# A change to a kernel

A Trainium2 kernel in raw Bass. Each change is traced through the code before it is run; then its result is given, and at the end why.

## The inputs

From the reference program:

~~~python
kernel_name = 'mk_seq_postln_d4_jaxref_r8_6eb67b'
~~~

The reference program's inputs, by name, type and shape:

~~~text
L0_attn_x: float32 [16, 256, 128]
L0_attn_Wq: float32 [128, 128]
L0_attn_bq: float32 [128]
L0_attn_Wk: float32 [128, 128]
L0_attn_bk: float32 [128]
L0_attn_Wv: float32 [128, 128]
L0_attn_bv: float32 [128]
L0_attn_Wo: float32 [128, 128]
L0_attn_bo: float32 [128]
L0_ffn_router_w: float32 [128, 8]
L0_ffn_w1: float32 [8, 128, 512]
L0_ffn_b1: float32 [8, 512]
L0_ffn_w2: float32 [8, 512, 128]
L0_ffn_b2: float32 [8, 128]
L1_attn_W: float32 [384, 128]
L1_attn_b: float32 [384]
L1_ffn_W_r: float32 [128, 128]
L1_ffn_W_k: float32 [128, 128]
L1_ffn_W_v: float32 [128, 128]
L1_ffn_mu_r: float32 [128]
L1_ffn_mu_k: float32 [128]
L2_attn_Wq: float32 [128, 128]
L2_attn_Wk: float32 [128, 128]
L2_attn_Wv: float32 [128, 128]
L2_attn_Wo: float32 [128, 128]
L2_ffn_W_r: float32 [128, 128]
L2_ffn_W_k: float32 [128, 128]
L2_ffn_W_v: float32 [128, 128]
L2_ffn_mu_r: float32 [128]
L2_ffn_mu_k: float32 [128]
L3_attn_W_q: float32 [128, 64]
L3_attn_W_k: float32 [128, 64]
L3_attn_W_v: float32 [128, 64]
L3_attn_W_o: float32 [64, 128]
L3_ffn_gate_w: float32 [16, 128]
L3_ffn_w1: float32 [16, 128, 512]
L3_ffn_w2: float32 [16, 512, 128]
~~~

## The kernel

This version passes the check below. Parts that the changes do not touch are left out, as marked.

~~~python
from contextlib import ExitStack
import numpy as np
import concourse.bass as bass
from concourse import mybir
P = 128
D = 128
SEQS = 16
S = 256
TILES = SEQS * S // P
HEADS = 16
DH = D // HEADS
SLOTS = 4
EPS = 1e-5
E0 = 8
# ... lines 15 to 19 left out
E3 = 16
CAP3 = 320
HIDE = -1e30
RW = D + 4
SPARE = SLOTS * 4 * P
# ... lines 25 to 35 left out
class Seq:
    def __init__(self, n, slot, least, turn):
        self.n, self.slot, self.least, self.turn = n, slot, least, turn
    def back(self, k):
        return self.n - (k if isinstance(self.n, int) else min(k, self.least))
def sweep(eng, lags, step, n=SEQS, lead=0):
    def peeled(s):
        step(lambda k: Seq(s - k, (s - k) % SLOTS, s - k, (s - k) // SLOTS) if 0 <= s - k < n else None)
    first = lags - 1 + lead
    full = n - first
    for s in range(first):
        peeled(s)
    with eng.Fori(0, full // SLOTS) as i:
        for c in range(SLOTS):
            s0 = first + c
            step(lambda k: Seq(SLOTS * i + (s0 - k), (s0 - k) % SLOTS, s0 - k,
                               i + (s0 - k) // SLOTS))
    for s in range(first + full // SLOTS * SLOTS, n + lags - 1):
        peeled(s)
# ... lines 55 to 58 left out
        self.res, self.res_sb = slots("res", [P, 2, D]), sem("res_sb" + name)
# ... lines 60 to 63 left out
        self.ln_x = sem("ln_x" + name)
def behind(at, k):
    return lambda i: at(i + k)
def wait(eng, sem, n):
    if isinstance(n, int) and n <= 0:
        return
    eng.wait_ge(sem, n)
def wait_apart(eng, sem, n, passed):
    wait(eng, sem, n)
    eng.sem_inc(passed, 1)
def post_norm_stack(nc, x, mats, cols, rows, router0, pack0,
                    w_l3, wo_l3, gate, pack3, out):
    with ExitStack() as ctx:
        def sb(name, shape, dt=F32, at=ctx):
            return at.enter_context(nc.sbuf_tensor(name, shape, dt))
        def sem(name):
            return ctx.enter_context(nc.semaphore(name))
        xg = sb("xg", [P, TILES, D])
# ... lines 82 to 88 left out
        ident = sb("ident", [P, P])
# ... lines 90 to 92 left out
        half_id = sb("half_id", [P, 2, P], BF16)
        hide_k = sb("hide_k", [P, 2, P], BF16)
# ... lines 95 to 101 stand in the diff
        res, res_sb, ln_x = every.res, every.res_sb, every.ln_x
        zero_col = sb("zero_col", [P, 1])
        xr = [sb(f"xr{i}", [P, 2, 2, RW]) for i in range(SLOTS)]
        xrt = [sb(f"xrt{i}", [P, S]) for i in range(2)]
        EM = max(E0, E3)
        NG = GROUPS0 + 1
        LD = 64
        rw0 = sb("rw0", [P, E0])
        rw3 = sb("rw3", [P, E3])
# ... lines 111 to 115 left out
        base3 = sb("base3", [P, 2, E3])
# ... lines 117 to 124 left out
        lg = [sb(f"lg{i}", [P, 2, EM]) for i in range(2)]
# ... lines 126 to 157 left out
        p0 = psum("p0", [P, 512])
        p1 = psum("p1", [P, 512])
        pt = psum("pt", [P, 2, 512])
        pm = psum("pm", [P, 2, 512])
        po = psum("po", [P, 2, 512])
        passed = sem("passed")
# ... lines 164 to 171 left out
        x_loaded = [sem(f"x_loaded{i}") for i in range(SLOTS)]
        xt_ps = sem("xt_ps")
        xt_sb = sem("xt_sb")
# ... lines 175 to 199 left out
        xb_sb = sem("xb_sb")
        W_IN = 16 * 8
# ... lines 202 to 208 stand in the diff
            return wm[:, MATS.index(name), :]
        def col(name):
# ... lines 211 to 213 left out
        def load_x(sp, q, done, normed):
            if normed == "mixed":
                wait_apart(sp, mixed.ln_x, 2 * (q.n + 1), passed)
            else:
                if normed:
                    wait_apart(sp, ln_x, 2 * (normed - SEQS + q.n + 1), passed)
                else:
                    sp.wait_ge(x_first, 16)
# ... lines 222 to 232 stand in the diff
        def norm_stats(dve, q, done, of=None):
            of = of or every
            dve.wait_ge(of.res_sb, done + q.n + 1)
            for t in range(2):
                nc.vector.bn_stats(of.st[q.slot][:, t, :], of.res[q.slot][:, t, :]).then_inc(of.ln_st, 1)
            for t in range(2):
                wait_apart(dve, of.ln_st, 2 * (done + q.n) + 1 + t, passed)
                nc.vector.bn_aggr(of.mv[q.slot][:, t, :], of.st[q.slot][:, t, :]).then_inc(of.ln_mv, 1)
        def norm_rstd(pool, q, done, of=None):
            of = of or every
            wait_apart(pool, of.ln_mv, 2 * (done + q.n + 1), passed)
            nc.gpsimd.tensor_scalar(of.ve[q.slot][:, :, :], of.mv[q.slot][:, :, 1:2], EPS, None,
                                    ALU.add).then_inc(of.ln_ve, 1)
# ... lines 246 to 256 stand in the diff
        T0 = 4
        V0 = T0 + 1
        assert (V0 + 4) % 8 == 1
        def heads_sync(sp, a, g, n, routed):
            def step(at):
                if (q := at(0)):
                    load_x(sp, q, g, n)
# ... lines 264 to 269 left out
                if (q := at(1)):
# ... lines 271 to 273 left out
                    wait_apart(sp, ts_ps, 16 * (a + q.back(3)), passed)
                    sp.dma_start(qs[q.slot][MAX_AT::DH, :, :].rearrange("r h k -> r (h k)"),
                                 zt[:, 0:S // 2].bitcast(BF16)).then_inc(stacked[q.slot], 16)
                    for part in range(3):
                        wait_apart(sp, parts_sb, 3 * (a + q.n) + part + 1, passed)
                        for r, of in enumerate(PAIRS):
                            for i, stack in enumerate((qs, ks)):
                                if of[i] == part:
                                    sp.dma_start(stack[q.slot][r::DH, :, :].rearrange("r h k -> r (h k)"),
                                                 parts[q.slot % 2][:, part, i, :]).then_inc(stacked[q.slot], 16)
                if routed and (q := at(6)):
                    wait_apart(sp, ln_x, 2 * (n + q.n + 1), passed)
# ... lines 286 to 292 stand in the diff
                last = nc.tensor.matmul(dst[HALF * of_pair:HALF * of_pair + HALF], left[:, of_pair::2], right,
                                        start=first, stop=True, skip_group_check=not first)
            return last
        def heads_tensor(pe, a, g, causal, layer, routed):
            def half(stack, q, g, at_head):
                return stack[q.slot][HALF * g:HALF * g + HALF, at_head, :]
            def scores(qt, jt, qm, jm, u):
# ... lines 300 to 303 left out
                if qt:
                    pe.wait_ge(stacked[qt.slot], SPLITS * (a // SLOTS + qt.turn + 1))
                    pe.wait_ge(mrows[qt.slot], 32 * (a // SLOTS + qt.turn + 1))
                    wait(pe, e_sb, 16 * (a + qt.n) + 2 * jt + u - 1)
                if qm:
                    if jm == 0:
                        pe.wait_ge(stacked[qm.slot], SPLITS * (a // SLOTS + qm.turn + 1))
# ... lines 311 to 370 left out
            def between(at, j, u):
# ... lines 372 to 387 left out
                if (j, u) == (1, 1) and (q := at(3)):
# ... lines 389 to 392 left out
                    wait_apart(pe, m_parts, 4 * (a + q.n + 1), passed)
# ... lines 394 to 405 left out
                if routed and (j, u) == (3, 1) and (q := at(6)):
# ... lines 407 to 409 left out
                        pe.wait_ge(mt_sb, a + at(3).n + 1)
                    if at(5):
# ... lines 412 to 418 stand in the diff
                if (j, u) == (4, 0) and (q := at(5)):
                    pe.wait_ge(ont_sb, a + q.n + 1)
                    if at(0):
                        pe.wait_ge(parts_sb, 3 * (a + at(0).n + 1))
                    for t in range(2):
                        last = pe.matmul(p1[:, S + t * P:S + t * P + P], ont[q.slot % 2][:, t * P:t * P + P],
                                         mat(f"o{layer}"), start=True, stop=True)
                    last.then_inc(y_ps, 1)
                if routed and (j, u) == (4, 1) and (q := at(7)):
                    if at(6):
                        pe.wait_ge(xrt_sb, at(6).n + 1)
                    ranks_tensor(pe, q, 0, E0, p0[:, S:S + 2 * E0])
                if routed and (j, u) == (5, 1) and (q := at(6)):
                    pe.wait_ge(xrt_sb, q.n + 1)
                    wait(pe, lg_sb, q.n)
                    if at(0):
                        pe.wait_ge(parts_sb, 3 * (a + at(0).n + 1))
                    if at(5):
                        pe.wait_ge(res_sb, n_of(layer) + at(5).n + 1)
# ... lines 438 to 466 left out
            def step(at):
                for j in range(8):
                    for u in range(2):
                        scores(at(3) if j >= T0 else at(4), (j - T0) % 8, at(2) if j >= M0 else at(3), (j - M0) % 8, u)
                        between(at, j, u)
                    if (q := at(3) if j >= V0 else at(4)):
                        times_v(q, (j - V0) % 8)
# ... lines 474 to 476 left out
        def heads_scalar(act, a, g, causal, routed):
# ... lines 478 to 485 left out
            def step(at):
                for j in range(8):
                    if j in (1, V0) and (q := at(4)):
                        part = slice(0, 2) if j == 1 else slice(2, 4)
# ... lines 490 to 503 left out
                    if 1 <= j <= 3 and (q := at(0)):
# ... lines 505 to 510 left out
                        to = parts[q.slot % 2][:, j - 1, :, :]
# ... lines 512 to 528 left out
        def heads_vector(dve, a, n, causal, layer, routed):
# ... lines 530 to 554 left out
            def step(at):
                for j in range(8):
# ... lines 557 to 583 left out
                    if j == 6 and (q := at(4)):
# ... lines 585 to 595 left out
                        for t, bank in ((0, p0), (1, p1)):
                            dve.wait_ge(o_rc2, 2 * (a + q.n) + t + 1)
                            o = bank[:, :].rearrange("p (h d) -> p h d", d=32)
# ... lines 599 to 601 left out
                                                    ALU.mult).then_inc(o_nrm, 1)
                    if j == 5 and (q := at(5)):
# ... lines 604 to 612 stand in the diff
                            put(dve, q, 0, E0, 2, base0, p0[:, S:S + 2 * E0], j + 5)
            sweep(dve, 9 if routed else 6, step, lead=SLOTS if routed else 0)
        def heads_pool(pool, a, n, layer, routed):
            for i in range(SLOTS):
                nc.gpsimd.memset(qs[i][:, :, :].rearrange("p h k -> p (h k)").bitcast(F32), 0.0).then_inc(stack_zero, 1)
            def step(at):
                if routed and (q := at(8)):
                    wait_apart(pool, place_sb, q.n + 1, passed)
                    number(pool, q, 0, xr[q.slot][:, :, :, D:D + 1])
                    scatter(pool, q, 0, xr[q.slot][:, 0], xs0)
                if layer == 0 and (q := at(3)):
# ... lines 624 to 626 left out
                    wait(pool, res_sb, q.back(3))
# ... lines 628 to 636 left out
        pt0, pt1, pm0, pm1, po0, po1 = (b[:, i, :] for b in (pt, pm, po) for i in range(2))
# ... lines 638 to 740 left out
        with ExitStack() as mem:
            mix = [sb(f"mix{i}", [P, 2, S], F32, mem) for i in range(2)]
            before = [sb(f"before{i}", [P, 2, S], F32, mem) for i in range(2)]
# ... lines 744 to 774 left out
            def step(at):
                if (q := at(0)):
                    copy_xt(act, q, g)
                    act.wait_ge(xt_sb, g + q.n + 1)
                    wait(act, mix_sb, 2 * (a + q.back(1)))
                    for c in range(2):
                        nc.scalar.mul(before[q.slot % 2][:, c, :], xt[q.slot][:, 0:S],
                                      omu[:, 2 * layer - 2 + c:2 * layer - 1 + c]).then_inc(before_sb, 1)
                at = behind(at, 1)
                if (q := at(1)):
                    act.wait_ge(r_ps, a + q.n + 1)
                    nc.scalar.activation(rs[q.slot][:, :, :], p1[:, 0:S].rearrange("p (t d) -> p t d", t=2),
                                         ACT.Sigmoid).then_inc(r_sb, 1)
                    act.wait_ge(k_ps, a + q.n + 1)
                    wait(act, ka_sb, a + q.back(1))
                    nc.scalar.activation(kr[q.slot % 2][:, :], pt0[:, 0:S], ACT.Relu).then_inc(kr_sb, 1)
            sweep(act, 5, step)
        def mixing_vector(dve, a, g, n, layer):
            def step(at):
# ... lines 794 to 804 left out
                if (q := at(2)):
# ... lines 806 to 810 left out
                    nc.vector.tensor_tensor(res[q.slot][:, :, :], gv[s][:, :, :], xg[:, bass.ds(2 * q.n, 2), :],
                                            ALU.add).then_inc(res_sb, 1)
                    norm_stats(dve, q, n)
            sweep(dve, 5, step)
        def mixing_pool(pool, a, n):
            def step(at):
                at = behind(at, 1)
                if (q := at(1)):
                    s = q.slot % 2
                    pool.wait_ge(kr_sb, a + q.n + 1)
                    wait(pool, vf_ps, a + q.back(1))
                    nc.gpsimd.tensor_tensor(ka[s][:, :], kr[s][:, :], kr[s][:, :], ALU.mult).then_inc(ka_sb, 1)
# ... lines 823 to 833 stand in the diff
            lowt = [sb(f"lowt{i}", [LD, S], F32, mem) for i in range(2)]
            low = [sb(f"low{i}", [P, S], F32, mem) for i in range(2)]
            elt = [sb(f"elt{i}", [LD, S], F32, mem) for i in range(2)]
            el = [sb(f"el{i}", [P, S], F32, mem) for i in range(2)]
            tok = [sb(f"tok{i}", [P, 2, 2, LD], F32, mem) for i in range(SLOTS)]
            am = [sb(f"am{i}", [P, 3, P], F32, mem) for i in range(2)]
            zq = [sb(f"zq{i}", [P, 2, LD], F32, mem) for i in range(2)]
            den = [sb(f"den{i}", [P, 2], F32, mem) for i in range(2)]
            den2 = [sb(f"den2_{i}", [P, 2], F32, mem) for i in range(2)]
# ... lines 843 to 868 stand in the diff
                    pe.wait_ge(vt3_sb, q.n + 1)
                    wait(pe, am_sb, 2 * q.n)
                    pe.matmul(pt1[:, 0:S], vt3[s][:, 0:P], qt3[s][:, :], start=True, stop=True)
# ... lines 872 to 877 stand in the diff
                    pe.matmul(pm0[:, LD:2 * LD], upto[:, 0, :], k1, start=False, stop=True).then_inc(z3_ps, 1)
                if (q := at(2)):
                    pe.wait_ge(o3_sb, q.n + 1)
                    wait(pe, ot3_sb, q.n)
# ... lines 882 to 894 stand in the diff
                        last = pe.matmul(pt0[:, t * P:t * P + P], xq[:, t * P:t * P + P],
                                         wl[:, 0:2, :].rearrange("p a b -> p (a b)"), start=True, stop=True)
                    last.then_inc(tok_ps, 1)
# ... lines 898 to 969 stand in the diff
                        last = nc.vector.tensor_tensor(res[q.slot][:, t:t + 1, :],
                                                       bank[:, t * P:t * P + P].unsqueeze(1),
# ... lines 972 to 984 stand in the diff
                    load_x(sp, q, g, n)
            sweep(sp, lags, step)
        xs0 = nc.dram_tensor("sorted0", (E0 * ROOM0 + 8 * S, RW), F32).ap()
        yd0 = nc.dram_tensor("result0", (SPARE + 2 * SEQS * S, D), F32).ap()
        xs3 = nc.dram_tensor("sorted3", (E3 * CAP3 + SEQS * S, RW), F32).ap()
        yd3 = nc.dram_tensor("result3", (SPARE + SEQS * S, D), F32).ap()
        DUMP = E3 * CAP3
        lg_ps, lg_sb, seen_sb, top_sb, topi_sb, topf_sb = (sem(s) for s in (
            "lg_ps", "lg_sb", "seen_sb", "top_sb", "topi_sb", "topf_sb"))
        oh_sb, sel_sb, rank_ps, rank_sb, pick_sb, pl_sb = (sem(s) for s in (
            "oh_sb", "sel_sb", "rank_ps", "rank_sb", "pick_sb", "pl_sb"))
        gap_sb, eg_sb, wt_sb, place_sb = (sem(s) for s in (
# ... lines 997 to 1029 stand in the diff
                for t in range(2):
                    nc.vector.max(top[s][:, t, :], lg[s][:, t, 0:E]).then_inc(top_sb, 1)
            elif part == 2:
                for t in range(2):
                    wait_apart(dve, top_sb, 2 * k + 1 + t, passed)
                    nc.vector.max_index(topi[s][:, t, :], top[s][:, t, :], lg[s][:, t, 0:E]).then_inc(topi_sb, 1)
            elif part == 3:
# ... lines 1037 to 1055 left out
        def put(dve, q, a, E, choices, base, bank, part):
# ... lines 1057 to 1101 left out
            else:
# ... lines 1103 to 1111 left out
                elif part == 3:
                    dve.wait_ge(rank_sb, k + 1)
                    dve.wait_ge(pick_sb, 2 * SEQS + q.n + 1)
                    nc.vector.tensor_reduce(both, pick[s][:, :, :, 0:E], AX.X, ALU.add).then_inc(pl_sb, 1)
# ... lines 1116 to 1127 left out
                elif part == 6:
                    dve.wait_ge(wt_sb, w0 + 6)
                    nc.vector.tensor_tensor(pl[s][:, 3, :], lost, keep, ALU.mult).then_inc(wt_sb, 1)
                elif part == 7:
                    dve.wait_ge(wt_sb, w0 + 7)
                    wait(dve, scattered[q.slot], 64 * (SEQS // SLOTS) + 32 * q.turn)
                    nc.vector.tensor_tensor(place[q.slot][:, 0, :], pl[s][:, 3, :], dump[:, of_seq],
# ... lines 1135 to 1149 stand in the diff
            wait(pe, rank_sb, a + q.n)
            s, before = sel[q.slot], seen[q.slot][:, 0:E]
            pe.matmul(bank[:, 0:E], upto16[:, :], s[:, 0, 0:E], start=True, stop=False)
            pe.matmul(bank[:, 0:E], ones16[:, :], before, start=False, stop=True)
            pe.matmul(bank[:, E:2 * E], upto16[:, :], s[:, 1, 0:E], start=True, stop=False)
            pe.matmul(bank[:, E:2 * E], ones16[:, :], s[:, 0, 0:E], start=False, stop=False)
            pe.matmul(bank[:, E:2 * E], ones16[:, :], before, start=False, stop=True).then_inc(rank_ps, 1)
        def exp_gaps(act, q, a, E):
            s = q.slot % 2
            act.wait_ge(gap_sb, 2 * (a + q.n + 1))
            nc.scalar.activation(eg[s][:, :, 0:E], gap[s][:, :, 0:E], ACT.Exp).then_inc(eg_sb, 1)
        numbered = sem("numbered")
        def number(pool, q, a, ids):
            nc.gpsimd.tensor_scalar(ids, ids, float(SLOTS * S), None, ALU.add).then_inc(numbered, 1)
            wait_apart(pool, numbered, a + q.n + 1, passed)
        def scatter(pool, q, i, tile, rows):
            for t in range(2):
                pool.indirect_dma_start(
# ... lines 1168 to 1180 stand in the diff
        grp_i = sb("grp_i", [P, E0], I32)
        grp = sb("grp", [P, E0])
        cum = sb("cum", [P, E0])
        past = sb("past", [P, NG, E0])
        spent = sb("spent", [P, NG, E0])
# ... lines 1186 to 1194 left out
        def list_tensor(pe):
            pe.wait_ge(seen_sb, SEQS + 1)
            pe.wait_ge(lg_sb, SEQS)
            pe.matmul(p1[:, 0:E0], ones16[:, :], seen[0][:, 0:E0], start=True, stop=True).then_inc(count_ps, 1)
        def list_vector(dve):
            done = [0]
# ... lines 1201 to 1264 left out
            def step(at):
                if (q := at(1)) and (first or not (isinstance(q.n, int) and q.n < SLOTS)):
                    e = sp.value_load(g_exp[0:1, bass.ds(q.n, 1)], min_val=0, max_val=E0 - 1) if first else q.n
                    wait_apart(sp, yt_sb, a + q.back(3), passed)
                    load_weights(q.slot, e)
                if (q := at(0)):
                    if first:
                        r = sp.value_load(g_off[0:1, bass.ds(q.n, 1)], min_val=0, max_val=E0 * ROOM0 + 7 * S)
                    else:
                        r = q.n * CAP3
                    wait_apart(sp, to_row_sb, a + q.back(3), passed)
                    sp.dma_start(xe[q.slot][:, 0:2, :], rows_in[bass.ds(r, 2 * P), :].rearrange("(t p) d -> p t d", p=P)
                                 ).then_inc(rows_in_sb[q.slot], 16)
                    if not first:
                        sp.dma_start(xe[q.slot][0:T - 2 * P, 2, :], rows_in[bass.ds(r + 2 * P, T - 2 * P), :]
                                     ).then_inc(rows_in_sb[q.slot], 16)
# ... lines 1281 to 1313 left out
            def step(at):
                if (q := at(1)):
                    wait(act, yt_ps, a + q.back(1))
                    for c in range(FC):
                        act.wait_ge(he_ps, 4 * (a + q.n) + c + 1)
                        nc.scalar.activation(he[q.slot % 2][:, c, 0:T], hb[c][:, 0:T], ACT.Gelu_apprx_tanh,
                                             bias=we[q.slot][:, B1_AT + c:B1_AT + c + 1] if biased else zero_col[:, :]
                                             ).then_inc(he_sb, 1)
# ... lines 1322 to 1354 left out
        part = [sb(f"part{i}", [P, 2, D]) for i in range(2)]
# ... lines 1356 to 1362 left out
            def step(at):
                if (q := at(3)):
                    pool.wait_ge(to_row_sb, a + q.n + 1)
                    wait_apart(pool, ye_sb, a + q.n + 1, passed)
                    for i, m in pieces(T):
                        pool.indirect_dma_start(
                            out=rows, out_offset=bass.IndirectOffsetOnAxis(ap=to_row[q.slot][0:m, i:i + 1], axis=0),
                            in_=ye[q.slot][0:m, i, :], in_offset=None).then_inc(grp_out[q.slot], 16)
# ... lines 1371 to 1374 left out
            def step(at):
                if (q := at(0)):
                    wait_apart(sp, mixed.res_sb, a + q.back(3), passed)
                    for c in range(choices):
                        sp.dma_start(yr[q.slot][:, :, c, :],
                                     rows[bass.ds(SPARE + c * SEQS * S + q.n * S, S), :].rearrange("(t p) d -> p t d", p=P)
                                     ).then_inc(gathered[q.slot], 16)
                then(at)
            sweep(sp, lags, step)
        def combine_pool(pool, a, then=None):
            def step(at):
                if then:
                    then(behind(at, 6))
                if (q := at(3)):
                    norm_rstd(pool, q, a, mixed)
            sweep(pool, 12 if then else 5, step)
        def combine_vector(dve, a, choices, got, then=None):
# ... lines 1392 to 1432 left out
        N = SEQS
# ... lines 1434 to 1436 left out
        def _(sp):
# ... lines 1438 to 1440 left out
            sp.dma_start(row1[:, :], rows).then_inc(w_in, 16)
            sp.dma_start(rw0[:, :], router0).then_inc(w_in, 16)
            sp.dma_start(rw3[:, :], gate).then_inc(w_in, 16)
            sp.dma_start(wl[:, :, :], w_l3.rearrange("p (m d) -> p m d", d=LD)).then_inc(w_in, 16)
            for t in range(2):
                sp.dma_start(wo[t * LD:t * LD + LD, :], wo_l3).then_inc(w_in, 16)
            sp.dma_start(xg[:, 2 * FIRST:, :], x[2 * FIRST:].rearrange("t p d -> p t d")).then_inc(x_in, 16)
            heads_sync(sp, 0, 0, 0, True)
            sp.wait_ge(consts, CONSTS)
            sp.dma_start(xs0[E0 * ROOM0:E0 * ROOM0 + 8 * S, :].rearrange("(e p r) d -> p e (r d)", p=P, e=8),
                         zt[:, 0:2 * RW].unsqueeze(1).to_broadcast([P, 8, 2 * RW])).then_inc(zeroed, 16)
            list_sync(sp)
            experts_sync(sp, 0, True)
            sp.dma_start(xs3[0:E3 * CAP3, :].rearrange("n d -> (n d)").rearrange("(e p k) -> p e k", p=P, e=E3),
                         zt[:, :].unsqueeze(1).to_broadcast([P, E3, CAP3 * RW // P])).then_inc(zeroed, 16)
            sp.dma_start(yd3[SPARE:SPARE + SEQS * S, :].rearrange("n d -> (n d)").rearrange("(e p k) -> p e k", p=P, e=SEQS),
                         zt[:, 0:2 * D].unsqueeze(1).to_broadcast([P, SEQS, 2 * D])).then_inc(zeroed, 16)
            load_x_combined(sp, N)
# ... lines 1459 to 1466 stand in the diff
        def _(pe):
            pe.wait_ge(w_in, W_IN)
            pe.wait_ge(consts, CONSTS)
            pe.wait_ge(consts_v, CONSTS_V)
            pe.matmul(po0[:, 0:3 * D], ones[0:1, :], row1[:, :], start=True, stop=True)
            by_half(po1[:, 0:2], ident[:, :], cv[:, 0:2]).then_inc(rows_ps, 1)
# ... lines 1473 to 1475 left out
            experts_tensor(pe, 0, S, NG)
            single_tensor(pe, N, N)
# ... lines 1478 to 1485 stand in the diff
            heads_scalar(act, 0, 0, False, True)
            experts_scalar(act, 0, S, NG, True)
            single_scalar(act, N)
# ... lines 1489 to 1496 stand in the diff
            for i in range(SLOTS):
                nc.vector.memset(va[i][:, :, :, DH:DH + 1], 1.0).then_inc(consts_v, 1)
                nc.vector.memset(va[i][:, :, :, DH + 1:], 0.0).then_inc(consts_v, 1)
                nc.vector.memset(xt[i][:, 0:1], 0.0).then_inc(consts_v, 1)
            dve.wait_ge(consts, 2)
            nc.vector.tensor_scalar(minus_id[:, :], ident16[:, :], -1.0, None, ALU.mult).then_inc(consts_v, 1)
            nc.vector.tensor_reduce(max_row[:, :], ident[:, :].rearrange("p (g r) -> p g r", g=2)[:, :, MAX_AT:MAX_AT + 3 * DH:DH],
# ... lines 1504 to 1517 left out
            for i in range(len(ROWS)):
                nc.vector.tensor_copy(rowb[:, i, :], po0[:, i * D:i * D + D]).then_inc(rows_sb, 1)
# ... lines 1520 to 1525 left out
            count_from_zero()
            heads_vector(dve, 0, 0, False, 0, True)
            list_vector(dve)
            experts_vector(dve, 0, S, NG, True)
            combine_vector(dve, 0, 2, 0, then=single_vector(dve, N))
# ... lines 1531 to 1540 stand in the diff
            g = nc.gpsimd
            for t, v in ((ident, 0.0), (ones, 1.0), (upto, 1.0), (hide_k, 0.0), (hide_q, HIDE), (half, -0.5),
                         (zt, 0.0), (zero_col, 0.0), (half_id, 0.0), (ones16, 1.0), (upto16, 1.0), (ident16, 0.0)):
                g.memset(t[tuple([slice(None)] * len(t.shape))], v).then_inc(cleared, 1)
            CLEARED = 12
            pool.wait_ge(cleared, CLEARED)
# ... lines 1547 to 1552 left out
            for rows_of, p_at in ((slice(0, P), HALF), (slice(0, HALF), 0)):
                for r in range(2):
                    g.affine_select(out=half_id[:, r, HALF * r:HALF * r + HALF],
                                    in_=half_id[:, r, HALF * r:HALF * r + HALF], compare_op=ALU.not_equal,
                                    fill=1.0, base=-p_at, pattern=[[-1, HALF]], channel_multiplier=1).then_inc(consts, 1)
# ... lines 1558 to 1565 left out
            g.iota(iota_e[:, :], [[1, EM]], base=0, channel_multiplier=0, **ig).then_inc(consts, 1)
            g.iota(iota_g[:, :], [[1, NG]], base=0, channel_multiplier=0, **ig).then_inc(consts, 1)
            g.iota(dump[:, :], [[P, TILES]], base=DUMP, channel_multiplier=1, **ig).then_inc(consts, 1)
            g.iota(base0[:, :, :], [[0, 2], [ROOM0, E0]], base=-1, channel_multiplier=0, **ig).then_inc(consts, 1)
# ... lines 1570 to 1581 stand in the diff
            heads_pool(pool, 0, 0, 0, True)
            experts_pool(pool, 0, S, NG, yd0)
            combine_pool(pool, 0, then=lambda at: (q := at(4)) and norm_rstd(pool, q, N))
# ... lines 1585 to 1592 stand in the diff
def kernel(**inputs):
    import numpy as _np
# ... lines 1595 to 1639 left out
~~~

## The check

Each version is built for the chip and then run in the instruction-level simulator with its race detector on. The run must end, and the outputs must be finite and agree with the reference within bounds. A version can fail by a data race, a semaphore race, a deadlock, NaN or inf, wrong values, a read of memory that it has not written, or a refusal by the build. The simulator fills memory that was never written with NaN and refuses most reads of bytes that still belong to an earlier tile. The race detector takes semaphore waits and drains, with what follows from them, as order. Queue order serves between TensorE's matmuls and transposes, except in the row-tile case below; on another engine it does not order a compute instruction's write after an earlier compute instruction's read, whatever the distance. It also counts as data races, when nothing orders them, two engines on one PSUM bank and 32-partition quadrant, reads included; two matmuls from different row tiles of one tiling mode into one bank and quadrant; and two Pool instructions in which different Q7 cores both read or both write the same 16 partitions, the cores being counted from each operand's start partition. A wait on an engine's compute instruction covers its earlier compute instructions. Most reads of SBUF or PSUM bytes last written under another tensor's name are refused, padding included.

## Change 1, to the kernel above

~~~diff
--- before.py
+++ after.py
@@ -95,7 +95,8 @@
         hide_q = sb("hide_q", [P, 2, P], BF16)
         half = sb("half", [P, 2])
         omu = sb("omu", [P, 4])
-        xs = [sb(f"xs{i}", [P, 2, RW]) for i in range(SLOTS)]
+        xs = [sb(f"xs{i}", [P, 2, D]) for i in range(SLOTS)]
+        rows3 = [sb(f"rows3_{i}", [P, 2, RW]) for i in range(SLOTS)]
         xt = [sb(f"xt{i}", [P, 1 + S]) for i in range(SLOTS)]
         every = Norm(sb, sem, "")
         mixed = Norm(sb, sem, "_m")
@@ -202,7 +203,7 @@
         FIRST = 2
         CONSTS = 21
         cleared = sem("cleared")
-        xr_loaded = [sem(f"xr_loaded{i}") for i in range(SLOTS)]
+        rows_moved = [sem(f"rows_moved{i}") for i in range(SLOTS)]
         xrt_ps, xrt_sb = sem("xrt_ps"), sem("xrt_sb")
         SPLITS = 16 * (2 * len(PAIRS) + 1)
         def mat(name):
@@ -222,11 +223,11 @@
                     if not (isinstance(q.n, int) and q.n < FIRST):
                         sp.wait_ge(x_in, 16)
             wait_apart(sp, xt_ps, done + q.back(3), passed)
-            sp.dma_start(xs[q.slot][:, :, 0:D], xg[:, bass.ds(2 * q.n, 2), :]).then_inc(x_loaded[q.slot], 16)
+            sp.dma_start(xs[q.slot][:, :, :], xg[:, bass.ds(2 * q.n, 2), :]).then_inc(x_loaded[q.slot], 16)
         def transpose_x(pe, q, done):
             pe.wait_ge(x_loaded[q.slot], 16 * (done // SLOTS + q.turn + 1))
-            pe.transpose(p0[:, 0:P], xs[q.slot][:, 0, 0:D], ident[:, :])
-            pe.transpose(p0[:, P:S], xs[q.slot][:, 1, 0:D], ident[:, :]).then_inc(xt_ps, 1)
+            pe.transpose(p0[:, 0:P], xs[q.slot][:, 0, :], ident[:, :])
+            pe.transpose(p0[:, P:S], xs[q.slot][:, 1, :], ident[:, :]).then_inc(xt_ps, 1)
         def copy_xt(act, q, done):
             act.wait_ge(xt_ps, done + q.n + 1)
             nc.scalar.copy(xt[q.slot][:, 1:1 + S], p0[:, 0:S]).then_inc(xt_sb, 1)
@@ -246,11 +247,12 @@
             pool.wait_ge(of.ln_ve, done + q.n + 1)
             nc.gpsimd.tensor_tensor(of.rstd[q.slot][:, :, :], of.ve[q.slot][:, :, :],
                                     half[:, :].unsqueeze(2), ALU.pow).then_inc(of.ln_rs, 1)
-        def norm_apply(dve, q, done, of=None):
+        def norm_apply(dve, q, done, of=None, rows=None):
             of = of or every
             dve.wait_ge(of.ln_rs, done + q.n + 1)
             for t in range(2):
-                nc.vector.tensor_scalar(xg[:, bass.ds(2 * q.n + t, 1), :], of.res[q.slot][:, t:t + 1, :],
+                to = rows[:, t:t + 1, 0:D] if rows is not None else xg[:, bass.ds(2 * q.n + t, 1), :]
+                nc.vector.tensor_scalar(to, of.res[q.slot][:, t:t + 1, :],
                                         of.mv[q.slot][:, t, 0:1], of.rstd[q.slot][:, t, :],
                                         ALU.subtract, ALU.mult).then_inc(of.ln_x, 1)
         M0 = 1
@@ -286,7 +288,7 @@
                     wait_apart(sp, scattered[q.slot], 64 * q.turn, passed)
                     for c in range(2):
                         sp.dma_start(xr[q.slot][:, c, :, 0:D], xg[:, bass.ds(2 * q.n, 2), :]
-                                     ).then_inc(xr_loaded[q.slot], 16)
+                                     ).then_inc(rows_moved[q.slot], 16)
             sweep(sp, 7, step, lead=SLOTS if routed else 0)
         def by_half(dst, left, right, first=True):
             for of_pair in range(2):
@@ -412,7 +414,7 @@
                         pe.wait_ge(ont_sb, a + at(5).n + 1)
                     if at(8):
                         pe.wait_ge(rank_sb, at(8).n + 1)
-                    pe.wait_ge(xr_loaded[q.slot], 32 * (q.turn + 1))
+                    pe.wait_ge(rows_moved[q.slot], 32 * (q.turn + 1))
                     for t in range(2):
                         last = pe.transpose(p0[:, t * P:t * P + P], xr[q.slot][:, 0, t, 0:D], ident[:, :])
                     last.then_inc(xrt_ps, 1)
@@ -604,9 +606,9 @@
                         norm_apply(dve, q, n)
                     if routed:
                         if j >= 5 and (q := at(6)):
-                            choose(dve, q, 0, E0, 2, j - 5)
+                            choose(dve, q, 0, E0, 2, p1[:, 0:2 * E0], j - 5)
                         if j < 3 and (q := at(7)):
-                            choose(dve, q, 0, E0, 2, j + 3)
+                            choose(dve, q, 0, E0, 2, p1[:, 0:2 * E0], j + 3)
                         if j >= 2 and j != 4 and (q := at(7)):
                             put(dve, q, 0, E0, 2, base0, p0[:, S:S + 2 * E0], j - 2 if j < 4 else j - 3)
                         if j < 2 and (q := at(8)):
@@ -823,11 +825,6 @@
                 if (q := at(2)):
                     norm_rstd(pool, q, n)
             sweep(pool, 5, step)
-        def norm_pool(pool, n, lags, lag):
-            def step(at):
-                if (q := at(lag)):
-                    norm_rstd(pool, q, n)
-            sweep(pool, lags, step)
         with ExitStack() as mem:
             qt3 = [sb(f"qt3_{i}", [LD, S], F32, mem) for i in range(2)]
             vt3 = [sb(f"vt3_{i}", [LD, S], F32, mem) for i in range(2)]
@@ -843,26 +840,41 @@
             inv3 = [sb(f"inv3_{i}", [P, 2], F32, mem) for i in range(SLOTS)]
             o3 = [sb(f"o3_{i}", [P, 2, LD], F32, mem) for i in range(2)]
             ot3 = [sb(f"ot3_{i}", [P, P], F32, mem) for i in range(2)]
+            xt3 = [sb(f"xt3_{i}", [P, S], F32, mem) for i in range(2)]
         t3_ps, tok_ps, low_sb, el_sb, qt3_sb, vt3_sb, tok_sb = (sem(s) for s in (
             "t3_ps", "tok_ps", "low_sb", "el_sb", "qt3_sb", "vt3_sb", "tok_sb"))
         a3_ps, z3_ps, am_sb, zq_sb, den_sb = (sem(s) for s in ("a3_ps", "z3_ps", "am_sb", "zq_sb", "den_sb"))
         o3_ps, o3_sb, ot3_ps, ot3_sb, y3_ps = (sem(s) for s in ("o3_ps", "o3_sb", "ot3_ps", "ot3_sb", "y3_ps"))
-        def linear_tensor(pe, g, n):
-            def step(at):
-                if (q := at(0)):
+        def linear_sync(sp, g, n):
+            def step(at):
+                if (q := at(0)):
+                    load_x(sp, q, g, n)
+                if (q := at(6)):
+                    wait_apart(sp, ln_x, 2 * (n + q.n + 1), passed)
+                    sp.dma_start(xg[:, bass.ds(2 * q.n, 2), :], rows3[q.slot][:, :, 0:D]).then_inc(rows_moved[q.slot], 16)
+            sweep(sp, 7, step)
+        def linear_tensor(pe, g, n, a):
+            logits, ranks = pm0[:, S:S + 2 * E3], pm1[:, S:S + 2 * E3]
+            def step(far):
+                at = behind(far, 1)
+                if (q := far(0)):
                     wait(pe, xt_sb, g + q.n)
                     wait(pe, vt3_sb, q.back(1))
                     transpose_x(pe, q, g)
-                ahead = at(0)
-                at = behind(at, 1)
                 if (q := at(2)):
                     s = q.slot % 2
                     pe.wait_ge(am_sb, 2 * (q.n + 1))
                     wait(pe, o3_sb, q.n)
+                    if far(6):
+                        pe.wait_ge(xrt_sb, a + far(6).n + 1)
                     k0, k1 = tok[q.slot][:, 0, 1, :], tok[q.slot][:, 1, 1, :]
                     pe.matmul(po0[:, 0:LD], am[s][:, 0, :], k0, start=True, stop=True)
                     pe.matmul(po0[:, LD:2 * LD], am[s][:, 1, :], k0, start=True, stop=False)
                     pe.matmul(po0[:, LD:2 * LD], am[s][:, 2, :], k1, start=False, stop=True).then_inc(o3_ps, 1)
+                if (q := far(7)):
+                    if far(4):
+                        pe.wait_ge(res_sb, n + far(4).n)
+                    ranks_tensor(pe, q, a, E3, ranks)
                 if (q := at(1)):
                     s = q.slot % 2
                     pe.wait_ge(qt3_sb, q.n + 1)
@@ -872,6 +884,8 @@
                     pe.matmul(pt1[:, S:S + P], vt3[s][:, P:S], qt3[s][:, P:S], start=True, stop=True).then_inc(a3_ps, 1)
                     pe.wait_ge(tok_sb, q.n + 1)
                     wait(pe, zq_sb, q.n)
+                    if far(6):
+                        pe.wait_ge(lg_sb, a + far(6).n + 1)
                     k0, k1 = tok[q.slot][:, 0, 1, :], tok[q.slot][:, 1, 1, :]
                     pe.matmul(pm0[:, 0:LD], upto[:, 0, :], k0, start=True, stop=True)
                     pe.matmul(pm0[:, LD:2 * LD], upto[:, 1, :], k0, start=True, stop=False)
@@ -882,13 +896,20 @@
                     wait(pe, res_sb, n + q.n)
                     pe.transpose(po1[:, 0:P], o3[q.slot % 2][:, :, :].rearrange("p t d -> p (t d)"),
                                  ident[:, :]).then_inc(ot3_ps, 1)
+                if (q := far(5)):
+                    pe.wait_ge(ln_x, 2 * (n + q.n + 1))
+                    if at(2):
+                        pe.wait_ge(o3_sb, at(2).n + 1)
+                    wait(pe, xrt_sb, a + q.n)
+                    pe.transpose(po0[:, S:S + P], rows3[q.slot][:, 0, 0:D], ident[:, :])
+                    pe.transpose(po0[:, S + P:2 * S], rows3[q.slot][:, 1, 0:D], ident[:, :]).then_inc(xrt_ps, 1)
                 if (q := at(0)):
                     xq = xt[q.slot][:, 1:1 + S]
                     pe.wait_ge(xt_sb, g + q.n + 1)
                     wait(pe, qt3_sb, q.n)
                     pe.matmul(p1[0:LD, 0:S], wl[:, 0, :], xq, start=True, stop=True)
-                    if ahead:
-                        pe.wait_ge(xt_sb, g + ahead.n + 1)
+                    if far(0):
+                        pe.wait_ge(xt_sb, g + far(0).n + 1)
                     pe.matmul(p0[0:LD, S:2 * S], wl[:, 2, :], xq, start=True, stop=True).then_inc(t3_ps, 1)
                     wait(pe, tok_sb, q.n)
                     for t in range(2):
@@ -898,72 +919,111 @@
                 if (q := at(2)):
                     pe.wait_ge(ot3_sb, q.n + 1)
                     wait(pe, res_sb, n + q.n)
+                    if far(7):
+                        pe.wait_ge(rank_sb, a + far(7).n + 1)
                     for t in range(2):
                         last = pe.matmul((pm1, po1)[t][:, t * P:t * P + P], ot3[q.slot % 2][t * LD:t * LD + LD, :],
                                          wo[t * LD:t * LD + LD, :],
                                          start=True, stop=True)
                     last.then_inc(y3_ps, 1)
-            sweep(pe, 5, step)
-        def linear_scalar(act, g):
-            def step(at):
-                if (q := at(0)):
+                if (q := far(5)):
+                    pe.wait_ge(xrt_sb, a + q.n + 1)
+                    if at(1):
+                        pe.wait_ge(zq_sb, at(1).n + 1)
+                    wait(pe, lg_sb, a + q.n)
+                    for t in range(2):
+                        last = pe.matmul(logits[:, t * E3:t * E3 + E3], xt3[q.slot % 2][:, t * P:t * P + P], rw3[:, :],
+                                         start=True, stop=True)
+                    last.then_inc(lg_ps, 1)
+            sweep(pe, 8, step)
+        def linear_scalar(act, g, a):
+            def step(far):
+                at = behind(far, 1)
+                if (q := far(7)):
+                    exp_gaps(act, q, a, E3)
+                if (q := far(0)):
                     copy_xt(act, q, g)
-                at = behind(at, 1)
                 if (q := at(2)):
                     act.wait_ge(ot3_ps, q.n + 1)
                     wait(act, y3_ps, q.back(1))
                     nc.scalar.copy(ot3[q.slot % 2][:, :], po1[:, 0:P]).then_inc(ot3_sb, 1)
+                if (q := far(5)):
+                    act.wait_ge(xrt_ps, a + q.n + 1)
+                    wait(act, lg_ps, a + q.back(1))
+                    nc.scalar.copy(xt3[q.slot % 2][:, :], po0[:, S:2 * S]).then_inc(xrt_sb, 1)
                 if (q := at(0)):
                     s = q.slot % 2
                     act.wait_ge(t3_ps, q.n + 1)
                     wait(act, a3_ps, q.back(1))
                     nc.scalar.copy(vt3[s][:, :], p0[0:LD, S:2 * S]).then_inc(vt3_sb, 1)
+                    wait(act, el_sb, 2 * q.back(1))
+                    nc.scalar.activation(lowt[s][:, :], p1[0:LD, 0:S], ACT.Relu, scale=-1.0).then_inc(low_sb, 1)
+                    act.wait_ge(tok_ps, q.n + 1)
+                    nc.scalar.activation(low[s][:, :], pt0[:, 0:S], ACT.Relu, scale=-1.0).then_inc(low_sb, 1)
                     act.wait_ge(low_sb, 2 * q.n + 1)
                     wait(act, tok_sb, q.back(1))
-                    nc.scalar.activation(elt[s][:, :], lowt[s][:, :], ACT.Exp).then_inc(el_sb, 1)
+                    nc.scalar.activation(elt[s][:, :], lowt[s][:, :], ACT.Exp, scale=-1.0).then_inc(el_sb, 1)
                     act.wait_ge(low_sb, 2 * q.n + 2)
-                    nc.scalar.activation(el[s][:, :], low[s][:, :], ACT.Exp).then_inc(el_sb, 1)
-            sweep(act, 5, step, lead=1)
-        def linear_vector(dve, n):
-            def step(at):
-                at = behind(at, 1)
+                    nc.scalar.activation(el[s][:, :], low[s][:, :], ACT.Exp, scale=-1.0).then_inc(el_sb, 1)
+            sweep(act, 8, step)
+        def linear_vector(dve, n, a):
+            logits, ranks = pm0[:, S:S + 2 * E3], pm1[:, S:S + 2 * E3]
+            def step(far):
+                at = behind(far, 1)
+                def routing(chosen, placed):
+                    if chosen is not None and (q := far(6)):
+                        choose(dve, q, a, E3, 1, logits, chosen)
+                    if placed is not None and (q := far(7)):
+                        put(dve, q, a, E3, 1, base3, ranks, placed)
+                routing(0, None)
                 if (q := at(2)):
                     s = q.slot % 2
                     dve.wait_ge(o3_ps, q.n + 1)
+                    dve.wait_ge(den_sb, 3 * q.n + 3)
                     nc.vector.tensor_tensor(o3[s][:, :, :], po0[:, 0:2 * LD].rearrange("p (t d) -> p t d", t=2),
                                             inv3[q.slot][:, :].unsqueeze(2).to_broadcast([P, 2, LD]),
                                             ALU.mult).then_inc(o3_sb, 1)
+                routing(1, 0)
                 if (q := at(1)):
                     s = q.slot % 2
                     dve.wait_ge(a3_ps, q.n + 1)
                     nc.vector.tensor_tensor(am[s][:, 0:2, :], pt1[:, 0:S].rearrange("p (a b) -> p a b", a=2),
                                             upto[:, :, :], ALU.mult).then_inc(am_sb, 1)
                     nc.vector.tensor_tensor(am[s][:, 2, :], pt1[:, S:S + P], upto[:, 0, :], ALU.mult).then_inc(am_sb, 1)
+                routing(2, 1)
+                if (q := at(1)):
                     dve.wait_ge(z3_ps, q.n + 1)
                     nc.vector.tensor_tensor(zq[s][:, :, :], pm0[:, 0:2 * LD].rearrange("p (t d) -> p t d", t=2),
                                             tok[q.slot][:, :, 0, :], ALU.mult).then_inc(zq_sb, 1)
+                routing(3, 2)
+                if (q := at(1)):
                     dve.wait_ge(zq_sb, q.n + 1)
                     nc.vector.tensor_reduce(den[s][:, :], zq[s][:, :, :], AX.X, ALU.add).then_inc(den_sb, 1)
+                routing(4, 3)
+                if (q := at(1)):
                     dve.wait_ge(den_sb, 3 * q.n + 1)
                     nc.vector.tensor_scalar(den2[s][:, :], den[s][:, :], 1e-6, None, ALU.max).then_inc(den_sb, 1)
+                routing(None, 4)
+                if (q := at(1)):
                     dve.wait_ge(den_sb, 3 * q.n + 2)
                     nc.vector.reciprocal(inv3[q.slot][:, :], den2[s][:, :]).then_inc(den_sb, 1)
-                    dve.wait_ge(den_sb, 3 * q.n + 3)
                 if (q := at(0)):
                     s = q.slot % 2
-                    dve.wait_ge(t3_ps, q.n + 1)
-                    wait(dve, el_sb, 2 * (q.back(1)))
-                    nc.vector.tensor_scalar(lowt[s][:, :], p1[0:LD, 0:S], 0.0, None, ALU.min).then_inc(low_sb, 1)
-                    dve.wait_ge(tok_ps, q.n + 1)
-                    nc.vector.tensor_scalar(low[s][:, :], pt0[:, 0:S], 0.0, None, ALU.min).then_inc(low_sb, 1)
                     dve.wait_ge(el_sb, 2 * q.n + 1)
                     nc.vector.scalar_tensor_tensor(qt3[s][:, :], p1[0:LD, 0:S], 0.0, elt[s][:, :], ALU.max,
                                                    ALU.add).then_inc(qt3_sb, 1)
+                routing(5, 5)
+                if (q := at(0)):
                     dve.wait_ge(el_sb, 2 * q.n + 2)
                     nc.vector.scalar_tensor_tensor(tok[q.slot][:, :, :, :].rearrange("p a b c -> p (a b c)"),
                                                    pt0[:, 0:S], 0.0, el[s][:, :], ALU.max, ALU.add).then_inc(tok_sb, 1)
+                routing(None, 6)
                 if (q := at(3)):
-                    norm_apply(dve, q, n)
+                    wait(dve, xrt_ps, a + q.back(3))
+                    wait(dve, rows_moved[q.slot], 16 * (SEQS // SLOTS) + 16 * q.turn)
+                    wait(dve, scattered[q.slot], 64 * (SEQS // SLOTS) + 32 * q.turn)
+                    norm_apply(dve, q, n, rows=rows3[q.slot])
+                routing(None, 7)
                 if (q := at(2)):
                     dve.wait_ge(y3_ps, q.n + 1)
                     for t, bank in ((0, pm1), (1, po1)):
@@ -972,13 +1032,16 @@
                                                        xg[:, bass.ds(2 * q.n + t, 1), :], ALU.add)
                     last.then_inc(res_sb, 1)
                     norm_stats(dve, q, n)
-            sweep(dve, 5, step)
-        def load_x_routed(sp, g, n, before, each):
-            def step(at):
-                if (q := at(0)):
-                    wait_apart(sp, scattered[q.slot], before // SLOTS + each * q.turn, passed)
-                    load_x(sp, q, g, n)
-            sweep(sp, 3, step)
+            sweep(dve, 8, step)
+        def linear_pool(pool, n, a):
+            def step(at):
+                if (q := at(8)):
+                    wait_apart(pool, place_sb, a + q.n + 1, passed)
+                    number(pool, q, a, rows3[q.slot][:, :, D:D + 1])
+                    scatter(pool, q, 0, rows3[q.slot], xs3)
+                if (q := at(3)):
+                    norm_rstd(pool, q, n)
+            sweep(pool, 9, step)
         def load_x_only(sp, lags, g, n):
             def step(at):
                 if (q := at(0)):
@@ -997,33 +1060,11 @@
             "gap_sb", "eg_sb", "wt_sb", "place_sb"))
         zeroed = sem("zeroed")
         scattered = [sem(f"scattered{i}") for i in range(SLOTS)]
-        def route_tensor(pe, a, g, E, rw):
-            def step(at):
-                if (q := at(0)):
-                    wait(pe, xt_sb, g + q.n)
-                    transpose_x(pe, q, g)
-                if (q := at(1)):
-                    ranks_tensor(pe, q, a, E, pt0)
-                if (q := at(0)):
-                    pe.wait_ge(xt_sb, g + q.n + 1)
-                    wait(pe, lg_sb, a + q.n)
-                    for t in range(2):
-                        last = pe.matmul(p1[:, t * E:t * E + E], xt[q.slot][:, 1 + t * P:1 + t * P + P], rw[:, :],
-                                         start=True, stop=True)
-                    last.then_inc(lg_ps, 1)
-            sweep(pe, 3, step)
-        def route_scalar(act, a, g, E):
-            def step(at):
-                if (q := at(0)):
-                    copy_xt(act, q, g)
-                if (q := at(1)):
-                    exp_gaps(act, q, a, E)
-            sweep(act, 3, step)
-        def choose(dve, q, a, E, choices, part):
+        def choose(dve, q, a, E, choices, bank, part):
             s, k = q.slot % 2, a + q.n
             if part == 0:
                 dve.wait_ge(lg_ps, k + 1)
-                nc.vector.tensor_copy(lg[s][:, :, 0:E], p1[:, 0:2 * E].rearrange("p (t e) -> p t e", t=2)
+                nc.vector.tensor_copy(lg[s][:, :, 0:E], bank.rearrange("p (t e) -> p t e", t=2)
                                       ).then_inc(lg_sb, 1)
             elif part == 1:
                 wait_apart(dve, lg_sb, k + 1, passed)
@@ -1135,15 +1176,6 @@
                                             ALU.add).then_inc(place_sb, 1)
         def count_from_zero():
             nc.vector.memset(seen[0][:, :], 0.0).then_inc(seen_sb, 1)
-        def route_vector(dve, a, E, choices, base):
-            count_from_zero()
-            def step(at):
-                for part in range(8):
-                    if (q := at(0)):
-                        choose(dve, q, a, E, choices, part)
-                    if (q := at(1)):
-                        put(dve, q, a, E, choices, base, pt0[:, 0:2 * E], part)
-            sweep(dve, 3, step)
         def ranks_tensor(pe, q, a, E, bank):
             pe.wait_ge(sel_sb, a + q.n + 1)
             pe.wait_ge(seen_sb, a // SEQS + a + q.n + 1)
@@ -1168,13 +1200,6 @@
                     out=rows, out_offset=bass.IndirectOffsetOnAxis(ap=place[q.slot][:, i, t:t + 1], axis=0),
                     in_=tile[:, t, :], in_offset=None).then_inc(scattered[q.slot], 16)
         sel2_sb = sem("sel2_sb")
-        def route_pool(pool, a, rows):
-            def step(at):
-                if (q := at(2)):
-                    wait_apart(pool, place_sb, a + q.n + 1, passed)
-                    number(pool, q, a, xs[q.slot][:, :, D:D + 1])
-                    scatter(pool, q, 0, xs[q.slot], rows)
-            sweep(pool, 3, step)
         count_f = sb("count_f", [P, E0])
         count_i = sb("count_i", [P, E0], I32)
         up_i = sb("up_i", [P, E0], I32)
@@ -1459,8 +1484,7 @@
             load_x_only(sp, 4, 2 * N, 2 * N)
             heads_sync(sp, N, 3 * N, 3 * N, False)
             load_x_only(sp, 4, 4 * N, 4 * N)
-            load_x_only(sp, 4, 5 * N, 5 * N)
-            load_x_routed(sp, 6 * N, 6 * N, 64 * N, 32)
+            linear_sync(sp, 5 * N, 5 * N)
             experts_sync(sp, NG, False)
             store_out(sp, N)
         @block.tensor
@@ -1478,8 +1502,7 @@
             mixing_tensor(pe, 0, 2 * N, 1)
             heads_tensor(pe, N, 3 * N, True, 2, False)
             mixing_tensor(pe, N, 4 * N, 2)
-            linear_tensor(pe, 5 * N, 5 * N)
-            route_tensor(pe, N, 6 * N, E3, rw3)
+            linear_tensor(pe, 5 * N, 5 * N, N)
             experts_tensor(pe, NG, CAP3, E3)
         @block.scalar
         def _(act):
@@ -1489,8 +1512,7 @@
             mixing_scalar(act, 0, 2 * N, 1)
             heads_scalar(act, N, 3 * N, True, False)
             mixing_scalar(act, N, 4 * N, 2)
-            linear_scalar(act, 5 * N)
-            route_scalar(act, N, 6 * N, E3)
+            linear_scalar(act, 5 * N, N)
             experts_scalar(act, NG, CAP3, E3, False)
         @block.vector
         def _(dve):
@@ -1531,10 +1553,12 @@
             mixing_vector(dve, 0, 2 * N, 2 * N, 1)
             heads_vector(dve, N, 3 * N, True, 2, False)
             mixing_vector(dve, N, 4 * N, 4 * N, 2)
-            linear_vector(dve, 5 * N)
             dve.wait_ge(wt_sb, 5 * N)
-            route_vector(dve, N, E3, 1, base3)
+            count_from_zero()
+            linear_vector(dve, 5 * N, N)
             experts_vector(dve, NG, CAP3, E3, False)
+            for s in rows_moved:
+                dve.wait_ge(s, 32 * (N // SLOTS))
             combine_vector(dve, N, 1, 32 * N)
         @block.gpsimd
         def _(pool):
@@ -1570,12 +1594,12 @@
             g.iota(base3[:, :, :], [[0, 2], [CAP3, E3]], base=-1, channel_multiplier=0, **ig).then_inc(consts, 1)
             for i in range(SLOTS):
                 g.memset(xr[i][:, :, :, D:], 0.0).then_inc(cleared, 1)
-                g.memset(xs[i][:, :, D:], 0.0).then_inc(cleared, 1)
+                g.memset(rows3[i][:, :, D:], 0.0).then_inc(cleared, 1)
             pool.wait_ge(cleared, CLEARED + 2 * SLOTS)
             for i in range(SLOTS):
                 g.iota(xr[i][:, :, :, D:D + 1], [[SEQS * S, 2], [P, 2], [0, 1]], base=SPARE + (i - SLOTS) * S,
                        channel_multiplier=1, **ig).then_inc(consts, 1)
-                g.iota(xs[i][:, :, D:D + 1], [[P, 2], [0, 1]], base=SPARE + (i - SLOTS) * S,
+                g.iota(rows3[i][:, :, D:D + 1], [[P, 2], [0, 1]], base=SPARE + (i - SLOTS) * S,
                        channel_multiplier=1, **ig).then_inc(consts, 1)
             g.iota(spare[:, :, :], [[4 * P, SLOTS], [P, 4]], base=0, channel_multiplier=1, **ig).then_inc(consts, 1)
             pool.wait_ge(consts, CONSTS + 2 * SLOTS + 1)
@@ -1585,8 +1609,7 @@
             mixing_pool(pool, 0, 2 * N)
             heads_pool(pool, N, 3 * N, 2, False)
             mixing_pool(pool, N, 4 * N)
-            norm_pool(pool, 5 * N, 5, 3)
-            route_pool(pool, N, xs3)
+            linear_pool(pool, 5 * N, N)
             experts_pool(pool, NG, CAP3, E3, yd3)
             combine_pool(pool, N)
 _INS = ["x", "mats", "cols", "rows", "router0", "pack0", "w_l3", "wo_l3", "gate", "pack3"]
~~~

### Trace

**Step 1. The hunks in order.**
- `xs` shrinks to [P,2,D]; new `rows3`, four slots of [P,2,RW].
- `xr_loaded` is renamed `rows_moved`; the waits in the heads keep `32 * (q.turn + 1)`.
- `load_x` and `transpose_x` index the whole `xs`.
- `norm_apply` gains `rows`, writing `rows3` instead of `xg`.
- `choose` takes a bank; the layer-0 callers pass `p1[:, 0:2 * E0]`.
- `norm_pool`, `load_x_routed`, `route_tensor`, `route_scalar`, `route_vector` and `route_pool` go.
- New `linear_sync` (moves `rows3` to `xg`, +16 on `rows_moved`), `linear_pool`, and `xt3` [P,S] x2.
- `linear_tensor` adds router transposes to `po0[:, S:2S]`, logits in `pm0[:, S:]` and ranks in `pm1[:, S:]`.
- `linear_scalar` takes over the negative parts through Relu with scale -1, the `xt3` copy and `exp_gaps`.
- `linear_vector` interleaves `choose` and `put`.
- Before `combine_vector`, DVE waits for `32 * (N // SLOTS)` on each `rows_moved`.
- Pool memsets and iotas now name `rows3`.

**Step 2. New names and contents.** `rows3` columns D onward get the memset, then the iota at column D. Columns 0:D get `norm_apply`. The scatter reads all RW columns, all written. The id starts at `SPARE + (i - SLOTS) * S + ...`, and `number` adds `SLOTS * S` per turn, so slot 0, turn 0 gives SPARE + 0. The values are right. `CLEARED + 2 * SLOTS` and `CONSTS + 2 * SLOTS + 1` still match the counts of instructions. Closed.

**Step 3. Arithmetic of the feature map.** ACT makes `lowt = relu(-x)`, then `Exp` with scale -1 gives exp(min(x,0)). DVE adds max(x,0). This is the same value as before. Both ACT ops read SBUF or PSUM and write SBUF, which is legal. `low_sb` rises twice per sequence, matching `2 * q.n + 1` and `+ 2`.

**Step 4. Space.** `rows3` adds 4·2·132·4 = 4224 bytes, `xs` gives back 128, and `xt3` adds 2048 inside `mem`. The total cannot be formed because allocations are left out.

**Step 5. Can the new waits form a cycle?** Let s be the step. PE `z3` waits `lg_sb` of s-6; DVE reads those logits at `routing(0, None)`, first in step s, from PE step s-1. PE `y3` waits `rank_sb` of s-7; its `put` runs in DVE step s, after the ranks issued earlier in PE step s. DVE's last wait is `y3_ps`. Pool at s waits `place_sb` of s-8, finished by DVE in step s-1. ACT's `exp_gaps` depends on lines left out, but no printed wait closes a cycle.

**Step 6. Bank po0.** The s-5 transposes wait `o3_sb` of `at(2)` (s-3), so DVE's read of `po0[:, 0:2*LD]` is over. The next `o3` matmuls wait `xrt_sb` of `far(6)`, the sequence transposed one step earlier. The bank is guarded both ways.

**Step 7. Bank pm0.** Logits wait `zq_sb` of `at(1)`; `z3` matmuls wait `lg_sb` of `far(6)`. Guarded both ways.

**Step 8. Bank pm1.** The users are `y3` for t=0 (columns 0:P), read by DVE in the residual sum, and the ranks in columns S on. Is the last DVE read of `pm1` over before the ranks are written?
PE step 7 runs ranks for sequence 0. The guard is `pe.wait_ge(res_sb, n + far(4).n)`, with far(4) = 3, so n + 3. `res_sb` rises once per sequence, after the t=1 sum, so n + 3 means sequences 0, 1 and 2 are done. Sequence 3's `y3` was issued in PE step 6, `at(2)` there being 6-3 = 3. Its `pm1` read is the last block of DVE step 6, and its increment makes n + 4.
The other waits before the ranks in PE step 7 are `vt3_sb` and `xt_sb` (ACT), `x_loaded` of sequence 7 (SP's load), `am_sb` of sequence 4 and `o3_sb` through sequence 3 (both early in DVE step 6), `xrt_sb` of sequence 1 (ACT), and `sel_sb` and `seen_sb` of sequence 0. The `choose` of sequence 0 runs in DVE step 6, its last part at `routing(5, 5)`, before the residual sum. `rank_sb` at a + 0 belongs to layer 0. None covers DVE's read of `pm1`.
The later `wait(pe, res_sb, n + q.n)` with q = 4 would cover it, but it stands after the ranks. The Trainium skill's PSUM page says the guard must be by bank and quadrant, and that disjoint columns still collide. TensorE may write `pm1[:, S:]` while VectorE reads `pm1[:, 0:P]`. In a middle trip, s = 12, the guard gives n + 8 where n + 9 is needed. At s = 20, far(4) is None; the residual of sequence 15 is at DVE step 18, and step 19's guard is n + 15, again one short.

**Step 9. `rows_moved` counts.** In layer 0 each sequence does two DMAs of 16 on its slot, so four turns give 4·32 = 128. `linear_sync` adds 16 per turn: 144, 160, 176, 192. The reuse guard in `linear_vector` is `16 * (SEQS // SLOTS) + 16 * q.turn`: 64, 80, 96, 112 for turns 0 to 3. Every one is met before the layer starts; turn 1 would need 144. So DVE's `norm_apply` of sequence 13 can write `rows3[1]` while the DMA of sequence 9 to `xg` still reads it.
Does another wait supply the order? `scattered` at 256 + 32·turn covers the Pool scatter: layer 0 gives 64·4 = 256. `xrt_ps` with `a + q.back(3)` covers the PE transpose. Neither covers the move of sequence 9. The move of sequence 9 is issued after the last load into `xs`, and no later SP DMA holds DVE in this layer.

**Step 10. Final wait.** `32 * (N // SLOTS)` is 128, already true after layer 0, while the last moves end at 192. `combine_vector`'s body is left out, so its `xg` read is not judged; this wait does not prove the last moves landed.

**Step 11. `xg` within the layer.** The move of sequence q to `xg` waits `ln_x`, which follows the residual read of `xg` on DVE. The load into `xs` precedes it through `x_loaded`, `xt_ps` and the later chain. Closed.

**Step 12. Weighing.** No printed line shows a deadlock or a value error certain on every schedule. Two accesses lack order in the counts themselves: `rows3` rewritten under a DMA read from sequence 13 on (a guard 64 too low), and ranks against the residual read on bank `pm1` from sequence 0's ranks on (a guard one too low). Both are data races. The remaining doubt is the unformed space total. The version is expected to fail with a data race.

Verdict before the run: it fails with a data race (chance of passing: 4 in 100).

### Result

The version failed with a data race.

~~~text
PsumBankConflict: PSUM bank conflict (core 0): PE WRITE(pm) and the earlier DVE READ(pm) both use PSUM bank 5, partitions 0-31, and nothing orders them: the earlier instruction is DVE instruction #2481 and engine PE is only synchronized with DVE instructions through #2475.
Prior Instruction I-19754 : DVE TensorTensor wait:S[y3_ps]>=4 out=[dt.float32@res3_set:[[256, 128], [1, 128]]] in=[dt.float32@pm_set+512:[[1024, 128], [1, 128]], dt.float32@xg_set+768:[[4096, 128], [1, 128]]] op=AluOpType.add 
Current Instruction I-11000 :  PE Matmult wait:S[rank_sb]>=R[PE_tmp_10997] out=[dt.float32@pm_set+768:[[1024, 128], [1, 16]]] in=[dt.bfloat16@sel0_set:[[32, 128], [1, 16]], dt.bfloat16@upto16_set:[[128, 128], [1, 128]]] start_tensor_calc=True stop_tensor_calc=False tile_size=(128, 128) tile_position=(0, 0) 
~~~

## Trying a fix

Step 8 found this: the sum over `pm_set+512` waits `y3_ps` >= 4, so sequence 3 (DVE #2481), and PE, known through #2475, writes ranks at `pm_set+768`. The guard needs one more. Steps 9 and 10 name two low `rows_moved` counts, needing 128 + 16·turn and 192.

~~~diff
--- before.py
+++ after.py
@@ -874,5 +874,5 @@
                 if (q := far(7)):
                     if far(4):
-                        pe.wait_ge(res_sb, n + far(4).n)
+                        pe.wait_ge(res_sb, n + far(4).n + 1)
                     ranks_tensor(pe, q, a, E3, ranks)
                 if (q := at(1)):
@@ -1021,5 +1021,5 @@
                 if (q := at(3)):
                     wait(dve, xrt_ps, a + q.back(3))
-                    wait(dve, rows_moved[q.slot], 16 * (SEQS // SLOTS) + 16 * q.turn)
+                    wait(dve, rows_moved[q.slot], 32 * (SEQS // SLOTS) + 16 * q.turn)
                     wait(dve, scattered[q.slot], 64 * (SEQS // SLOTS) + 32 * q.turn)
                     norm_apply(dve, q, n, rows=rows3[q.slot])
@@ -1559,5 +1559,5 @@
             experts_vector(dve, NG, CAP3, E3, False)
             for s in rows_moved:
-                dve.wait_ge(s, 32 * (N // SLOTS))
+                dve.wait_ge(s, 48 * (N // SLOTS))
             combine_vector(dve, N, 1, 32 * N)
         @block.gpsimd
~~~

Ranks in PE step s then follow the residual sum in the last block of DVE step s-1; that sum and what stands before it in DVE's queue need nothing of PE later than step s-1, so no cycle arises. The slot wait asks for the move of the sequence four earlier, which needs only an older `ln_x`. The final 192 equals all increments. No space is added. The remaining risk is a hidden fault in the interleaved routing or in left-out lines of `choose`, `put` and the experts; a pass is more likely. Chance of passing: 77 in 100.

The patched version passed the check.

The pass bears out the `res_sb` count and shows no deadlock; the patched version was not run on a chip. The patch cures the fault: the ranks now follow the last VectorE read of `pm1`. It gives up an overlap of the two on that bank, which was not allowed, and it also holds the TensorE work that stands between the ranks and the later `wait(pe, res_sb, n + q.n)`, which asks for the same count. The slot wait needs more than an older `ln_x`: it also needs what stands before the move in SP's queue, such as the `xt_ps` wait of `load_x`. That wait asks only for transposes of earlier steps, so it closes no cycle. The two `rows_moved` counts recount correctly, but no run tested them alone. The left-out lines brought no second fault.

## Why change 1 failed

The columns are disjoint, but bank and partitions are shared. The check applies this rule, and the Trainium skill's PSUM page states it for the chip: guard by bank and quadrant, not by address.

Before the change the ranks went to `pt0` in a sweep of their own, so `y3` was the only printed writer of `pm1` in this layer, and `wait(pe, res_sb, n + q.n)` stood before it.

A second rule covers `rows_moved`: a reused semaphore must be counted from what the earlier layer left, here 128. Before the change `norm_apply` wrote `xg` directly, and there was no move to guard.

A chip would be at risk as well: by that page, an overlap in time raises `PSUM_COLLISION` and mostly gives the reader wrong data (not run).

The trace in hindsight. Step 8 decided it. At s = 20 the ranks have no `res_sb` guard, but the `choose` of sequence 13 runs in DVE step 19, after the sum of sequence 15 in DVE step 18, so the `sel_sb` wait in `ranks_tensor` likely covers that read (the increment is left out). Step 19 is the last short one.

False: step 5, "DVE's last wait is `y3_ps`"; `norm_stats` follows and waits on `res_sb` and `ln_st`, which changes nothing there.

The counts of steps 9 and 10 hold. The message reports neither of them.

Step 5 leaned on left-out lines for `exp_gaps`, and step 4 left space open. The simulation reached this layer, so the build had room, and the pass of the patched version settles the deadlock doubt.

To carry over. When matmuls of a merged stage share a PSUM bank and quadrant with another stage's output, take the last read there before them and check that the semaphore value waited for covers that read, through its own increment or that of a later compute instruction or drain on its engine. When a semaphore is reused, recount what the earlier layer left on it.
